# Start of pass_2: zeroing of the layer-0 tiles moved to the Vector engine, and the first tile fill issued in two parts

A Trainium2 kernel in raw Bass, reviewed for correctness before it was run.

## The reference

~~~python
import numpy as np
import jax
import jax.numpy as jnp
def _softmax(x, axis=-1):
    return jax.nn.softmax(x, axis=axis)
def _gelu(x):
    return jax.nn.gelu(x, approximate=True)
def _silu(x):
    return jax.nn.silu(x)
def _sigmoid(x):
    return jax.nn.sigmoid(x)
def _layernorm(x, axis=-1, eps=1e-5):
    m = jnp.mean(x, axis=axis, keepdims=True)
    v = jnp.var(x, axis=axis, keepdims=True)
    return (x - m) / jnp.sqrt(v + eps)
def _scatter_add(tgt, idx, src, axis=0):
    return tgt.at[idx].add(src)
def _segment_sum(src, seg, n):
    return jax.ops.segment_sum(src, seg, n)
kernel_name = 'mk_conv_preact_d2_conv_nhwc64_85dc10'
def setup_inputs(seed: int = 0):
    np.random.seed(seed)
    _w = jnp.asarray
    def _rec_inputs():
        import jax
        import jax.numpy as jnp
        _gk = jax.random.key(seed)
        x = -0.000125 + 0.9999 * jax.random.normal(jax.random.fold_in(_gk, 1), (8, 256, 256, 64), jnp.float32)
        return x
    x = _rec_inputs()
    def _L0_conv_setup():
        import jax, jax.numpy as jnp
        import numpy as np
        MODES = 16
        DIMS = 2
        WIDTH = 64
        key = jax.random.key(seed)
        k1, k2, k3, k4 = jax.random.split(key, 4)
        scale = 1.0 / (np.sqrt(2.0) * WIDTH * WIDTH)
        bound = np.sqrt(1.0 / WIDTH)
        x = jax.random.normal(k1, (8, 256, 256, WIDTH), dtype=jnp.float32)
        conv = scale * jax.random.normal(k2, (2, MODES, MODES, WIDTH, WIDTH), dtype=jnp.float32)
        skip_kernel = jax.random.uniform(k3, (WIDTH, WIDTH), minval=-bound, maxval=bound, dtype=jnp.float32)
        skip_bias = jax.random.uniform(k4, (WIDTH,), minval=-bound, maxval=bound, dtype=jnp.float32)
        return {'x': x, 'conv': conv, 'skip_kernel': skip_kernel, 'skip_bias': skip_bias}
    _L0_conv_all = _L0_conv_setup()
    _L0_conv_in = {k: v for k, v in _L0_conv_all.items() if k in ('conv', 'skip_kernel', 'skip_bias', )}
    del _L0_conv_all
    def _L1_conv_setup():
        import jax, jax.numpy as jnp
        import numpy as np
        def _complex_matmul_2d(a, w):
            wr, wi = (w[..., 0], w[..., 1])
            ar, ai = (jnp.real(a), jnp.imag(a))
            out_r = jnp.einsum('bixy,ioxy->boxy', ar, wr) - jnp.einsum('bixy,ioxy->boxy', ai, wi)
            out_i = jnp.einsum('bixy,ioxy->boxy', ai, wr) + jnp.einsum('bixy,ioxy->boxy', ar, wi)
            return out_r + 1j * out_i
        key = jax.random.key(seed)
        ks = jax.random.split(key, 5)
        B, M, N, C, NM = (16, 256, 256, 64, 32)
        x = jax.random.normal(ks[0], (B, M, N, C), dtype=jnp.float32)
        fw_scale = 1.0 / (C * C) ** 0.5 * 0.5
        fw1 = jax.random.normal(ks[1], (C, C, NM, NM, 2), dtype=jnp.float32) * fw_scale
        fw2 = jax.random.normal(ks[2], (C, C, NM, NM, 2), dtype=jnp.float32) * fw_scale
        W = jax.random.normal(ks[3], (C, C), dtype=jnp.float32) * (1.0 / C ** 0.5)
        b = jnp.zeros((C,), dtype=jnp.float32)
        return {'x': x, 'fw1': fw1, 'fw2': fw2, 'W': W, 'b': b}
    _L1_conv_all = _L1_conv_setup()
    _L1_conv_in = {k: v for k, v in _L1_conv_all.items() if k in ('fw1', 'fw2', 'W', 'b', )}
    del _L1_conv_all
    return {
        "x": x,
        "L0_conv_conv": _L0_conv_in["conv"],
        "L0_conv_skip_kernel": _L0_conv_in["skip_kernel"],
        "L0_conv_skip_bias": _L0_conv_in["skip_bias"],
        "L1_conv_fw1": _L1_conv_in["fw1"],
        "L1_conv_fw2": _L1_conv_in["fw2"],
        "L1_conv_W": _L1_conv_in["W"],
        "L1_conv_b": _L1_conv_in["b"],
    }
def reference(x, L0_conv_conv, L0_conv_skip_kernel, L0_conv_skip_bias, L1_conv_fw1, L1_conv_fw2, L1_conv_W, L1_conv_b):
    import jax
    import jax.numpy as jnp
    def _L0_conv_ref(x, conv, skip_kernel, skip_bias):
        import jax, jax.numpy as jnp
        import numpy as np
        MODES = 16
        DIMS = 2
        WIDTH = 64
        spatial = x.shape[-DIMS - 1:-1]
        w = conv[0] + 1j * conv[1]
        x_ft = jnp.fft.rfftn(x, axes=(-3, -2))
        x_ft_trunc = x_ft[..., :MODES, :MODES, :]
        out_trunc = jnp.einsum('bxyi,xyio->bxyo', x_ft_trunc, w)
        out_ft = jnp.zeros(x_ft.shape[:-1] + (WIDTH,), dtype=x_ft.dtype)
        out_ft = out_ft.at[..., :MODES, :MODES, :].set(out_trunc)
        spectral = jnp.fft.irfftn(out_ft, s=spatial, axes=(-3, -2))
        skip = x @ skip_kernel + skip_bias
        return spectral + skip
    def _L1_conv_ref(x, fw1, fw2, W, b):
        import jax, jax.numpy as jnp
        import numpy as np
        def _complex_matmul_2d(a, w):
            wr, wi = (w[..., 0], w[..., 1])
            ar, ai = (jnp.real(a), jnp.imag(a))
            out_r = jnp.einsum('bixy,ioxy->boxy', ar, wr) - jnp.einsum('bixy,ioxy->boxy', ai, wi)
            out_i = jnp.einsum('bixy,ioxy->boxy', ai, wr) + jnp.einsum('bixy,ioxy->boxy', ar, wi)
            return out_r + 1j * out_i
        B, M, N, C = x.shape
        nm = fw1.shape[2]
        O = fw1.shape[1]
        xt = jnp.transpose(x, (0, 3, 1, 2))
        scale_fwd = jnp.sqrt(jnp.asarray(M * N, dtype=jnp.float32))
        x_ft = jnp.fft.rfft2(xt, s=(M, N)) / scale_fwd
        a = x_ft[:, :, :nm, :nm]
        blk1 = _complex_matmul_2d(a, fw1)
        blk2 = _complex_matmul_2d(a, fw2)
        out_ft = jnp.zeros((B, O, N, M // 2 + 1), dtype=x_ft.dtype)
        out_ft = out_ft.at[:, :, :nm, :nm].set(blk1)
        out_ft = out_ft.at[:, :, N - nm:, :nm].set(blk2)
        out = jnp.fft.irfft2(out_ft, s=(N, M))
        scale_bwd = jnp.sqrt(jnp.asarray(N * (M // 2 + 1), dtype=jnp.float32))
        out = out / scale_bwd
        out = jnp.transpose(out, (0, 2, 3, 1))
        res = out @ W + b
        return jax.nn.relu(res + out)
    def _gn(v, G=32, eps=1e-5):
        B_, H_, W_, C_ = v.shape
        g = v.reshape(B_, H_, W_, G, C_ // G)
        m = jnp.mean(g, axis=(1, 2, 4), keepdims=True)
        s = jnp.var(g, axis=(1, 2, 4), keepdims=True)
        return ((g - m) / jnp.sqrt(s + eps)).reshape(v.shape)
    def _ln_c(v, eps=1e-6):
        m = jnp.mean(v, axis=-1, keepdims=True)
        s = jnp.var(v, axis=-1, keepdims=True)
        return (v - m) / jnp.sqrt(s + eps)
    def _ln_t(v, eps=1e-5):
        m = jnp.mean(v, axis=-1, keepdims=True)
        s = jnp.var(v, axis=-1, keepdims=True)
        return (v - m) / jnp.sqrt(s + eps)
    def _to_tokens(v):
        B_, H_, W_, C_ = v.shape
        return v.reshape(B_, H_ * W_, C_)
    def _from_tokens(t, like):
        return t.reshape(like.shape)
    x = x + _L0_conv_ref(_gn(x), L0_conv_conv, L0_conv_skip_kernel, L0_conv_skip_bias)
    x = x + _L1_conv_ref(_gn(x), L1_conv_fw1, L1_conv_fw2, L1_conv_W, L1_conv_b)
    return x
_drawn_inputs = setup_inputs
def setup_inputs(seed=0):
    import zlib
    import numpy as np
    out = dict(_drawn_inputs(seed))
    spreads = {'L1_conv_b': (0.0, 0.1)}
    factors = {'L0_conv_conv': 200.0, 'L1_conv_fw1': 200.0, 'L1_conv_fw2': 200.0, 'L1_conv_W': 200.0}
    for name, (base, spread) in spreads.items():
        noise = np.random.default_rng([zlib.crc32(name.encode()), seed]).standard_normal(out[name].shape)
        drawn = base * np.exp(spread * noise) if base else spread * noise
        out[name] = jnp.asarray(drawn.astype(out[name].dtype))
    for name, factor in factors.items():
        out[name] = (out[name] * factor).astype(out[name].dtype)
    return out
~~~

## The kernel before

This version passed the check below.

Parts that the change does not touch are left out, as marked.

~~~python
from contextlib import ExitStack
import numpy as np
import concourse.bass as bass
from concourse import mybir
F32 = mybir.dt.float32
F16 = mybir.dt.float16
ALU = mybir.AluOpType
ACT = mybir.ActivationFunctionType
AX = mybir.AxisListType
N = 256
C = 64
P = 128
HALVES = N // P
K0 = 16
K1 = 32
EPS = 1e-5
CW = 16
QUADS = 4
ROW_W = 8
TURN_C = 4
COLUMN_K = 8
KC = 4
OH = C // 2
class Memory:
    def __init__(self, nc):
        self.nc, self.stack = nc, ExitStack()
    def sb(self, name, shape, dt=F32):
        return self.stack.enter_context(self.nc.sbuf_tensor(name, shape, dt))
    def ps(self, name, shape, dt=F32):
        return self.stack.enter_context(self.nc.psum_tensor(name, shape, dt))
    def sem(self, name):
        return self.stack.enter_context(self.nc.semaphore(name))
# ... lines 33 to 36 left out
def pass_1(nc, B, x, modes, lent, gram, constants, rows_dft, cols_dft, eye):
    with Memory(nc) as m:
# ... lines 39 to 49 left out
        constants_landed = m.sem("constants_landed")
        high = m.sem("parts_high")
        low = m.sem("parts_low")
        parts_used = m.sem("parts_used")
        gram_taken = m.sem("gram_taken")
# ... lines 55 to 63 left out
        STEPS = P // CW
        HALF_STEPS = 2 * STEPS
        TURN_STEPS = C // (2 * TURN_C)
# ... lines 67 to 73 left out
        LAST = B - 1
# ... lines 75 to 81 left out
        def _(sp):
            with sp.Fori(0, B) as b:
                for t in range(STEPS):
                    for i in range(QUADS):
                        hh, blk = divmod(i, 2)
                        sp.wait_ge(low, (b * STEPS + t) * QUADS + i + 1)
                        sp.dma_start(
                            stage[t % 2][i][:, :, :],
# ... lines 90 to 94 left out
        def _(act):
            def split(b, t, i):
                act.wait_ge(landed[t % 2][i], 16 * (b * (STEPS // 2) + t // 2 + 1))
                if i == 0:
                    act.wait_ge(parts_used, b * STEPS + t + 1)
                nc.scalar.activation(parts[t % 2][:, i, :, 0:C], stage[t % 2][i][:, :, :], ACT.Copy).then_inc(high, 1)
            def take_rows(b, parity, t, lag):
                act.wait_ge(rows_ready, 2 * (b * STEPS + t) + 1)
# ... lines 103 to 150 left out
        def _(dve):
            dve.sem_inc(low, 2 * QUADS)
            dve.sem_inc(gram_taken, 1)
            dve.sem_inc(modes_taken, 2)
# ... lines 155 to 161 left out
            def split(b, t, i):
                dve.wait_ge(high, (b * STEPS + t) * QUADS + i + 1)
                v = parts[t % 2]
                nc.vector.tensor_tensor(v[:, i, :, C:2 * C], stage[t % 2][i][:, :, :], v[:, i, :, 0:C],
                                        ALU.subtract).then_inc(low, 1)
            def take_rows(b, parity, t, lag):
                dve.wait_ge(rows_ready, 2 * (b * STEPS + t) + 2)
# ... lines 169 to 220 left out
            take_modes(B - 1, True)
        @block.gpsimd
        def _(pool):
            for n, (dst, src) in enumerate(constants):
# ... lines 225 to 227 left out
        def _(pe):
            def row_products(b, t, half):
                pe.wait_ge(rows_taken[half], b * STEPS + t + 1)
                v = parts[t % 2]
                n = 0
                for hh in range(HALVES):
                    if half == 0:
                        pe.wait_ge(low, (b * STEPS + t) * QUADS + 2 * (hh + 1) + 2 * QUADS)
                    for p, q in ((0, 0), (0, 1), (1, 0)):
                        for blk in range(2):
# ... lines 238 to 243 left out
            def gram_products(b, t, half):
                if t == 0 and half == 0:
                    pe.wait_ge(gram_taken, b + 1)
                for w in range(half * ROW_W, (half + 1) * ROW_W):
                    for hh in range(HALVES):
                        first = (t, w, hh) == (0, 0, 0)
                        final = (t, w, hh) == (STEPS - 1, CW - 1, HALVES - 1)
                        for blk in range(2):
                            col = parts[t % 2][:, 2 * hh + blk, w, :]
# ... lines 253 to 288 left out
            def image(b, parity, lag, last):
                for t in range(STEPS):
                    for half in range(2):
# ... lines 292 to 294 left out
                        if lag and s < TURN_STEPS:
                            turn(b - 1, 1 - parity, s)
                        elif lag and s < TURN_STEPS + 4:
                            columns(b - 1, *divmod(s - TURN_STEPS, 2))
                        elif lag and s >= TURN_STEPS + 6:
                            turn_columns(b - 1, s - TURN_STEPS - 6)
            pe.sem_inc(turn_ready, 2 * TURN_STEPS)
# ... lines 302 to 314 left out
def norm_0(nc, B, gram, apply, planes_d, x1, fw, fw_first, fw_second, landed, w):
    MODES = K0 * K0
    MC = 64
    MB = 32
    XB = 8
    KH = K0 // 2
    with Memory(nc) as m:
# ... lines 322 to 330 left out
        A = m.sb("A", [P, B, C])
# ... lines 332 to 336 left out
        S = m.sb("S", [P, 2, KH, B, K0])
# ... lines 338 to 383 left out
        BANKS = MODES // MB
        PIECES = 2 * B
# ... lines 386 to 398 left out
        def _(sp):
# ... lines 400 to 414 left out
            sp.wait_ge(planes_stored, 16 * 8)
        @block.gpsimd
        def _(pool):
            for d, other in ((0, 1), (1, 0)):
                nc.gpsimd.memset(both[d * C:(d + 1) * C, :, :, other, :], 0.0).then_inc(both_zeroed, 1)
            for d, other in ((slice(0, C), 1), (slice(C, P), 0)):
                nc.gpsimd.memset(apply[d, :, :, :, other], 0.0).then_inc(zeroed, 1)
            pool.wait_ge(rstd_ready, 1)
            for q in range(2):
                dst, src, scale = input_modes(1, 1, q)
                for k in range(KH):
                    nc.gpsimd.tensor_tensor(dst[:, k], src[:, k], scale.unsqueeze(1).to_broadcast([C, K0, B]),
                                            ALU.mult).then_inc(input_pool, 1)
            pool.wait_ge(zeroed, 2)
            pool.wait_ge(both_ready, 4)
            for d in range(2):
                half = slice(d * C, (d + 1) * C)
                for part in range(2):
                    nc.gpsimd.tensor_copy(apply[half, :, part, :, d], both[half, part, :, d, :]).then_inc(apply_ready, 1)
            pool.wait_ge(apply_ready, 4)
            for t in range(6):
                pool.wait_ge(plane_taken, 2 * (t + 1))
                high, low = plane_slots(t)
                nc.gpsimd.tensor_tensor(low, planes[t % 2][:, :, :], high, ALU.subtract).then_inc(plane_split, 1)
                plane = t // 2
                if t % 2 == 1:
# ... lines 441 to 447 left out
        def _(act):
            for n in range(2):
                act.wait_ge(var_ready, n + 1)
                nc.scalar.activation(std[:, :], var[:, :], ACT.Sqrt).then_inc(std_ready, 1)
                if n == 1:
# ... lines 453 to 458 left out
                    break
                def high(t):
                    nc.scalar.activation(xm_parts[t % 2][:, 0, :], piece(t), ACT.Copy, scale=1 / 16).then_inc(xm_high, 1)
                high(0)
                high(1)
                for n, (d, r) in enumerate(((0, 1), (1, 0))):
                    act.wait_ge(rstd_ready, n + 1)
# ... lines 466 to 472 left out
                for t in range(PIECES):
                    act.wait_ge(U_ready, t + 1)
                    nc.scalar.activation(piece(t), ps_apply[t % 2][:, :], ACT.Copy).then_inc(U_taken, 1)
                    if t + 2 < PIECES:
                        high(t + 2)
                def take_plane(t):
                    act.wait_ge(plane_ready, t + 1)
# ... lines 480 to 487 left out
        def _(dve):
# ... lines 489 to 527 left out
            dve.wait_ge(both_zeroed, 2)
            halves = [slice(0, C), slice(C, P)]
            for d, half in enumerate(halves):
                ins = nc.vector.tensor_scalar(both[half, 0, :, d, :], A[half, :, :], 16.0, None, ALU.mult)
# ... lines 532 to 548 left out
            for d in range(2):
                rows = slice(d * C, (d + 1) * C)
                ins = nc.vector.scalar_tensor_tensor(out=mixed_in[rows, 0, d, :], in0=shift[rows, :], scalar=float(N),
                                                     in1=mixed_in[rows, 0, d, :], op0=ALU.mult, op1=ALU.add)
# ... lines 553 to 607 left out
        def _(pe):
# ... lines 609 to 660 left out
            for t in range(6):
# ... lines 662 to 669 left out
                for x in range(XB):
                    half = slice(q * C, (q + 1) * C)
                    last = nc.tensor.matmul(ps_plane[t % 2][0:B * K0, x, :],
                                            S[half, r, x, :, :].rearrange("c b y -> c (b y)"), w["eye"][half, half],
# ... lines 674 to 678 left out
ROWS = ROWS_1 + 2 * K0 - 1
S1 = slice(2, P, 4)
C1_AGAIN = slice(3, P, 4)
C0 = slice(0, P, 8)
S0 = slice(1, P - 8, 8)
C1_FIRST = P - 7
def spread(j, n):
    return slice(j, j + 8 * (n - 1) + 1, 8)
PARTS_IN = 8
def relay_part(copy, D, by_channel, n):
    part = slice(n * C // PARTS_IN, (n + 1) * C // PARTS_IN)
    v = by_channel[:, part, :]
    for dst, src in ((v[:, :, S1], D[:, SIN_1:ROWS_1, part]), (v[:, :, C1_AGAIN], D[:, COS_1 + 1:SIN_1, part]),
# ... lines 692 to 696 left out
PROJECT_SCALE = 1.0 / (N * float(np.sqrt(np.float32(N * (N // 2 + 1)))))
def mix_project(nc, B, x1, fw, weights, landed, planes_1, w):
    SL = 2
    MG = K1 // 4
    R = 2 * 2 * B
    PASSES = C // OH
    CHUNKS_1 = K1 // KC
    CHUNK_STEPS = PASSES * KC
    STEPS = CHUNKS_1 * CHUNK_STEPS
    LOADS = CHUNKS_1 * PASSES
    BANKS = 4
    FLUSH = 8
    HB = B // 2
# ... lines 710 to 737 left out
    with Memory(nc) as m:
        blocks = [m.sb(f"blocks{i}", [P, 2, 2, B, K1]) for i in range(KC)]
        mixed = [m.sb(f"mixed{i}", [P, MG, 2, C]) for i in range(KC)]
        T = [m.sb(f"mix_turned{i}", [P, 2, 2, B, K1]) for i in range(KC + 1)]
# ... lines 742 to 774 left out
        def row_pieces(blk, h):
            first, end = rows_of(blk)[0], rows_of(blk)[-1] + 1
            if h == 0:
                return slice(COS_1 + first, COS_1 + end), slice(0, end - first)
            skip = 1 if first == 0 else 0
            return slice(SIN_1 + first + skip - 1, SIN_1 + end - 1), slice(skip, end - first)
        def store(eng, blk, h, signal):
            eng.wait_ge(out_high, rows_done(blk))
# ... lines 783 to 792 left out
        def _(sp):
# ... lines 794 to 798 left out
            for i in range(2):
                sp.wait_ge(stored[i], stores_of(i))
        @block.gpsimd
        def _(pool):
            def place(slot):
                f = slot % KC % 2
                half = slice(f * C, (f + 1) * C)
                if slot >= KC:
                    pool.wait_ge(ready, slot // KC * CHUNK_STEPS - KC + slot % KC + 1)
                nc.gpsimd.tensor_copy(blocks[slot % KC][half, f, :, :, :].rearrange("p r b y -> p b r y"),
                                      x1[half, :, x_of(f, slot) // 2, :, :]).then_inc(placed_pool, 1)
            for i in range(KC):
                place(i)
                nc.gpsimd.memset(blocks[i][0:C, 1, :, :, :], 0.0).then_inc(zeroed_pool, 1)
            for slot in range(KC, K1):
                place(slot)
# ... lines 815 to 850 left out
        def _(dve):
            def place(slot):
                f = 1 - slot % KC % 2
                src = slice((1 - f) * C, (2 - f) * C)
                nc.vector.tensor_copy(blocks[slot % KC][f * C:(f + 1) * C, f, :, :, :].rearrange("p r b y -> p b r y"),
                                      x1[src, :, x_of(f, slot) // 2, :, :]).then_inc(placed_dve, 1)
# ... lines 857 to 878 left out
            for d in range(2):
                half = slice(d * C, (d + 1) * C)
                nc.vector.tensor_tensor(W_eye[half, :], w["W"][half, :], w["eye"][half, half], ALU.add).then_inc(table_cleared, 1)
            nc.vector.memset(table[:, :, :, :, :, :], 0.0).then_inc(table_cleared, 1)
            nc.vector.memset(first_y[:, :], 0.0).then_inc(table_cleared, 1)
            dve.wait_ge(table_cleared, 4)
            for f in range(2):
                for r in range(2):
                    for part in range(2):
                        for h in range(2):
                            half, g = slice(part * C, (part + 1) * C), (r + part + h) % 2
                            minus = (r, part) == (1, 1) if h == 0 else ((r, part) == (0, 0)) != (f == 1)
                            nc.vector.tensor_scalar(table[half, f, r, g, h, :], W_eye[half, :], -1.0 if minus else 1.0, None,
# ... lines 892 to 920 left out
                                                start=True, stop=True, tile_position=(0, 32 * j))
                last.then_inc(ready, 1)
            def turn(slot):
                chunk, k = divmod(slot, KC)
                pe.wait_ge(taken, chunk * CHUNK_STEPS + KC + k + 1 + BANKS)
                for i in range(2):
                    if slot >= 1:
                        pe.wait_ge(turn_taken, 2 * (slot - 1) + i + 1)
                    for g in range(MG // 2):
                        last = nc.tensor.transpose(ps_turn[i][:, g, :],
                                                   mixed[k][:, i * MG // 2 + g, :, :].rearrange("p w o -> p (w o)"), w["eye"][:, :])
                    last.then_inc(turn_ready, 1)
            def project(k):
                n = number[k]
                for f in terms(k):
                    pe.wait_ge(turn_taken, 2 * (slot_of(f, k) + 1))
                if n == 0:
                    pe.wait_ge(table_ready, 18)
                if n >= 2:
                    pe.wait_ge(out_low, n - 1)
                for bh in range(2):
                    pairs = [(f, r) for f in terms(k) for r in range(2)]
                    for f, r in pairs:
                        last = nc.tensor.matmul(
                            ps_out[n % 2][:, bh, :, :, :].rearrange("p g h c -> p (g h c)"),
                            turned(slot_of(f, k))[:, f, r, bh * HB:(bh + 1) * HB, :].rearrange("p b y -> p (b y)"),
                            table[:, f, r, :, :, :].rearrange("p g h c -> p (g h c)"), start=((f, r) == pairs[0]),
                            stop=((f, r) == pairs[-1] and k > 0))
                    if k == 0:
                        last = nc.tensor.matmul(ps_out[n % 2][:, bh, 0, 0, :], first_y[0:1, :], bias_n[0:1, :],
                                                start=False, stop=True)
                last.then_inc(out_ready, 1)
            for step in range(STEPS + 8):
                for k in project_at(step):
                    project(k)
                slot = turn_at(step)
                if slot is not None:
                    turn(slot)
                if step < STEPS:
                    mix(step)
WB = 128
BLOCKS = N // WB
COPIES = 7
W2 = 32
UW = 8
UNITS = W2 // UW
CHUNKS = HALVES * N // W2
U = CHUNKS * UNITS
UB = U // BLOCKS
X_SLOTS = 4
Y_SLOTS = 4
GC = 4
GROUPS_2 = C // GC
LAST_TABLES = ("eye", "waves_w", "waves_h1", "waves_h0")
TURN_GROUPS = 2
FIRST_PARTS = {"dve": (0, 2, 4, 6), "act": (1, 5), "pool": (3, 7)}
PARTS_2 = GROUPS_2 // TURN_GROUPS
TILE_SHAPE = [P, WB // UW, C, UW]
def pass_2(nc, B, x, y, apply, planes_0, planes_1, w):
    with Memory(nc) as m:
        high_tile = [m.sb(f"high_tile{t}", TILE_SHAPE, F16) for t in range(BLOCKS)]
        low_tile = [m.sb(f"low_tile{t}", TILE_SHAPE, F16) for t in range(BLOCKS)]
        tile_0 = [m.sb(f"tile_0{t}", TILE_SHAPE, F16) for t in range(BLOCKS)]
        x_in = [m.sb(f"x_in{i}", [P, W2, C]) for i in range(X_SLOTS)]
        D = m.sb("planes_in", [P, ROWS, C], F16)
        by_channel = m.sb("by_channel", [P, C, P], F16)
        turned = [m.sb(f"x_turned{i}", [P, 2, UW // 2, P], F16) for i in range(2)]
        relu = [m.sb(f"relu{i}", [P, UW, C]) for i in range(2)]
        y_out = [m.sb(f"y_out{i}", [P, W2, C]) for i in range(Y_SLOTS)]
        ps_col = [m.ps(f"ps_col{i}", [P, WB // UW, GC, UW]) for i in range(2)]
        ps_turn = [m.ps(f"ps_xt{i}", [P, UW // 2, P]) for i in range(2)]
        ps_y = [m.ps(f"ps_y{i}", [P, C, UW]) for i in range(2)]
        ps_wave = [m.ps(f"ps_wave{i}", [P, C, UW]) for i in range(2)]
        tiles_cleared = m.sem("tiles_cleared")
        planes_cleared = m.sem("planes_cleared")
        planes_landed = m.sem("planes_landed")
        first_turned = {eng: m.sem(f"first_planes_turned_{eng}") for eng in FIRST_PARTS}
        planes_turned = m.sem("planes_turned")
        col_ready = m.sem("col_ready")
        col_high = m.sem("col_high")
        col_taken = m.sem("col_taken")
        tiles_filled = m.sem("tiles_filled")
        x_landed = [m.sem(f"x_landed{i}") for i in range(X_SLOTS)]
        turn_ready = m.sem("x_turn_ready")
        turn_high = m.sem("x_turn_high")
        turn_split = m.sem("x_turn_split")
        wave_ready = m.sem("wave_ready")
# ... lines 1008 to 1012 left out
        def chunk_at(ch):
            return ch // HALVES, ch % HALVES
        def group_of(u):
            t, g = divmod(u, UB)
            return (t == 1, 1 - t, g) if g < GROUPS_2 else None
        def group_number(b, t, g):
            return (b * BLOCKS + t) * GROUPS_2 + g
        @block.sync
        def _(sp):
            def load(b, ch):
                wq, hh = chunk_at(ch)
                sp.wait_ge(turn_ready, (b * CHUNKS + ch + 1) * UNITS)
                sp.dma_start(x_in[ch % X_SLOTS][:, :, :],
                             x[bass.ds(b, 1), hh * P:(hh + 1) * P, wq * W2:(wq + 1) * W2, :]
                             .rearrange("o h w c -> h (o w) c")).then_inc(x_landed[ch % X_SLOTS], 16)
            def image(b, last):
                for ch in range(CHUNKS):
                    wq, hh = chunk_at(ch)
                    sp.wait_ge(y_done, b * U + (ch + 1) * UNITS + 2)
                    sp.dma_start(y[bass.ds(b, 1), hh * P:(hh + 1) * P, wq * W2:(wq + 1) * W2, :]
                                 .rearrange("o h w c -> h (o w) c"),
                                 y_out[ch % Y_SLOTS][:, :, :]).then_inc(y_stored[ch % Y_SLOTS], 16)
                    if ch + X_SLOTS < CHUNKS:
                        load(b, ch + X_SLOTS)
                    elif not last:
                        load(b + 1, ch + X_SLOTS - CHUNKS)
            for i in range(Y_SLOTS):
                sp.sem_inc(y_stored[i], 1)
            sp.wait_ge(planes_landed, 32)
            for n in range(X_SLOTS):
                load(0, n)
            for b in range(B):
                image(b, b == B - 1)
            for i in range(Y_SLOTS):
                sp.wait_ge(y_stored[i], 16 * B * CHUNKS // Y_SLOTS + 1)
        def columns_of(v, g):
            return v[:, :, g * GC:(g + 1) * GC, :].rearrange("p k c w -> p k (c w)")
        def column_bank(b, t, g):
            if (b, t) == (0, 0) and g % 4 >= 2:
                return ps_wave[g % 2][:, :, :].rearrange("p (k c) w -> p k c w", c=GC)
            return ps_col[g % 2]
        @block.gpsimd
        def _(pool):
            def load_planes(b):
                if b == 1:
                    for eng, mine in FIRST_PARTS.items():
                        pool.wait_ge(first_turned[eng], len(mine))
                elif b > 1:
                    pool.wait_ge(planes_turned, PARTS_2 * (b - 1))
                bh, at = b // 4, b % 4 * K1
                pool.dma_start(D[:, 0:ROWS_1, :].rearrange("p k c -> p (k c)"),
                             planes_1[bh, at:at + K1].rearrange("y q g k c -> (y q g) (k c)")).then_inc(planes_landed, 16)
                pool.dma_start(D[0:4 * K0, ROWS_1:, :].rearrange("p k c -> p (k c)"),
                             planes_0[b].rearrange("y q g k c -> (y q g) (k c)")).then_inc(planes_landed, 16)
            def fill_tiles(b, t):
                pool.wait_ge(col_taken, group_number(b, t, GROUPS_2 - 1) + 3)
                high, low, zero = high_tile[t], low_tile[t], tile_0[t]
                for dst, src in ((low[C1_AGAIN], high[S1]),
                                 (zero[spread(0, K0)], high[C0]), (zero[spread(1, K0 - 1)], high[S0]),
                                 (zero[spread(2, K0)], low[C0]), (zero[spread(3, K0 - 1)], low[S0]),
                                 (zero[spread(4, K0 - 1)], high[spread(8, K0 - 1)]), (zero[spread(5, K0 - 1)], high[S0])):
                    pool.dma_start(dst, src).then_inc(tiles_filled, 16)
            load_planes(0)
            nc.gpsimd.memset(tile_0[0][:, :, :, :], 0.0).then_inc(tiles_cleared, 1)
            pool.wait_ge(planes_cleared, 1)
            pool.wait_ge(planes_landed, 32)
            for n in FIRST_PARTS["pool"]:
                relay_part(nc.gpsimd.tensor_copy, D, by_channel, n).then_inc(first_turned["pool"], 1)
            nc.gpsimd.memset(tile_0[1][:, :, :, :], 0.0).then_inc(tiles_cleared, 1)
            pool.wait_ge(tiles_cleared, BLOCKS)
            fill_tiles(0, 0)
            for b in range(1, B):
                fill_tiles(b - 1, 1)
                load_planes(b)
                pool.wait_ge(planes_landed, 32 * (b + 1))
                pool.wait_ge(col_ready, group_number(b - 1, BLOCKS - 1, GROUPS_2 - 1) + 1)
                for n in range(PARTS_2):
                    relay_part(nc.gpsimd.tensor_copy, D, by_channel, n).then_inc(planes_turned, 1)
                fill_tiles(b, 0)
            fill_tiles(B - 1, 1)
        @block.scalar
        def _(act):
            def columns(b, t, g):
                act.wait_ge(col_ready, group_number(b, t, g) + 1)
                nc.scalar.activation(columns_of(high_tile[t], g),
                                     column_bank(b, t, g)[:, :, :, :].rearrange("p k c w -> p k (c w)"), ACT.Copy, scale=1 / 16).then_inc(col_high, 1)
            def split(b, u):
                act.wait_ge(turn_ready, b * U + u + 1 + X_SLOTS * UNITS)
                act.wait_ge(y_ready, b * U + u + 1)
                nc.scalar.activation(turned[u % 2][:, 0, :, :], ps_turn[u % 2][:, :, :], ACT.Copy).then_inc(turn_high, 1)
            def image(b, last):
                for u in range(U):
                    if u + 1 < U:
                        split(b, u + 1)
                    elif not last:
                        split(b + 1, 0)
                    act.wait_ge(wave_ready, b * U + u + 1)
                    act.wait_ge(y_done, b * U + u + 1)
                    nc.scalar.activation(relu[u % 2][:, :, :], ps_wave[u % 2][:, :, :].rearrange("p c w -> p w c"), ACT.Relu,
                                         scale=1 / 16).then_inc(relu_ready, 1)
                    if group_of(u):
                        ahead, t, g = group_of(u)
                        if not ahead:
                            columns(b, t, g)
                        elif not last:
                            columns(b + 1, t, g)
            def copy(dst, src):
                return nc.scalar.activation(dst, src, ACT.Copy)
            act.sem_inc(relu_ready, 2)
            act.wait_ge(planes_cleared, 1)
            act.wait_ge(planes_landed, 32)
            for g in range(GROUPS_2):
                if g in (0, 6):
                    relay_part(copy, D, by_channel, FIRST_PARTS["act"][g // 6]).then_inc(first_turned["act"], 1)
                columns(0, 0, g)
            split(0, 0)
            for b in range(B):
                image(b, b == B - 1)
        @block.vector
        def _(dve):
            dve.sem_inc(col_taken, 2)
            dve.sem_inc(turn_split, 2)
            dve.sem_inc(y_done, 2)
            def columns(b, t, g):
                dve.wait_ge(col_high, group_number(b, t, g) + 1)
                nc.vector.scalar_tensor_tensor(out=columns_of(low_tile[t], g), in0=column_bank(b, t, g)[:, :, :, :].rearrange("p k c w -> p k (c w)"),
                                               scalar=1 / 16, in1=columns_of(high_tile[t], g),
                                               op0=ALU.mult, op1=ALU.subtract).then_inc(col_taken, 1)
            def split(b, u):
                dve.wait_ge(turn_high, b * U + u + 1)
                v = turned[u % 2]
                nc.vector.tensor_tensor(v[:, 1, :, :], ps_turn[u % 2][:, :, :], v[:, 0, :, :],
                                        ALU.subtract).then_inc(turn_split, 1)
            def image(b, last):
                for u in range(U):
                    if u + 1 < U:
                        split(b, u + 1)
                    elif not last:
                        split(b + 1, 0)
                    ch, j = divmod(u, UNITS)
                    if group_of(u):
                        ahead, t, g = group_of(u)
                        if not ahead:
                            columns(b, t, g)
                        elif not last:
                            columns(b + 1, t, g)
                    if j == 0:
                        dve.wait_ge(y_stored[ch % Y_SLOTS], b * (16 * CHUNKS // Y_SLOTS) + 16 * (ch // Y_SLOTS) + 1)
                    dve.wait_ge(relu_ready, b * U + u + 3)
                    dve.wait_ge(y_ready, b * U + u + 3)
                    nc.vector.scalar_tensor_tensor(out=y_out[ch % Y_SLOTS][:, j * UW:(j + 1) * UW, :],
                                                   in0=ps_y[u % 2][:, :, :].rearrange("p c w -> p w c"), scalar=1 / 16,
                                                   in1=relu[u % 2][:, :, :],
                                                   op0=ALU.mult, op1=ALU.add).then_inc(y_done, 1)
            nc.vector.memset(D[4 * K0:, ROWS_1:, :], 0.0).then_inc(planes_cleared, 1)
            dve.wait_ge(planes_cleared, 1)
            dve.wait_ge(planes_landed, 32)
            for g in range(GROUPS_2):
                for n in {0: (0, 2), 2: (4,), 6: (6,)}.get(g, ()):
                    relay_part(nc.vector.tensor_copy, D, by_channel, n).then_inc(first_turned["dve"], 1)
                columns(0, 0, g)
            split(0, 0)
            for b in range(B):
                image(b, b == B - 1)
        @block.tensor
        def _(pe):
            pe.sem_inc(turn_ready, X_SLOTS * UNITS)
            pe.sem_inc(y_ready, 2)
            def turn(b, u):
                ch, j = divmod(u, UNITS)
                if j == 0:
                    pe.wait_ge(x_landed[ch % X_SLOTS], 16 * (b * (CHUNKS // X_SLOTS) + ch // X_SLOTS + 1))
                pe.wait_ge(turn_split, b * U + u + 1)
                for k in range(UW // 2):
                    at = j * UW + 2 * k
                    last = nc.tensor.transpose(ps_turn[u % 2][:, k, :], x_in[ch % X_SLOTS][:, at:at + 2, :]
                                               .rearrange("p w c -> p (w c)"), w["eye"][:, :])
                last.then_inc(turn_ready, 1)
            def columns(b, t, g):
                if (b, t) != (0, 0):
                    pe.wait_ge(col_taken, group_number(b, t, g) + 1)
                elif g >= 4:
                    pe.wait_ge(col_taken, g - 1)
                if t == 0 and g % TURN_GROUPS == 0:
                    n = g // TURN_GROUPS
                    if b == 0:
                        for eng, mine in FIRST_PARTS.items():
                            if n in mine:
                                pe.wait_ge(first_turned[eng], mine.index(n) + 1)
                    else:
                        pe.wait_ge(planes_turned, PARTS_2 * (b - 1) + n + 1)
                for c in range(GC):
                    for q in range(2):
                        last = nc.tensor.matmul(column_bank(b, t, g)[:, :, c, :], by_channel[:, g * GC + c, :],
                                                w["waves_w"][:, q, t * WB:(t + 1) * WB], start=(q == 0), stop=(q == 1))
                last.then_inc(col_ready, 1)
            def image(b, last):
                for u in range(U):
                    ch, j = divmod(u, UNITS)
                    wq, hh = chunk_at(ch)
                    t = u // UB
                    w0 = wq * W2 + j * UW - t * WB
                    high, low, zero = (v[t][:, w0 // UW, :, :] for v in (high_tile, low_tile, tile_0))
                    if u + 1 < U:
                        turn(b, u + 1)
                    elif not last:
                        turn(b + 1, 0)
                    if u % UB == 0:
                        pe.wait_ge(tiles_filled, 16 * COPIES * (b * BLOCKS + t + 1))
                    pe.wait_ge(relu_ready, b * U + u + 1)
                    for q, v in enumerate((high, low)):
                        mm = nc.tensor.matmul(ps_wave[u % 2][:, :, :], w["waves_h1"][:, hh, q, :], v,
                                              start=(q == 0), stop=(q == 1))
                    mm.then_inc(wave_ready, 1)
                    pe.wait_ge(y_done, b * U + u + 1)
                    nc.tensor.matmul(ps_y[u % 2][:, :, :], w["waves_h0"][:, hh, :], zero, start=True, stop=False)
                    if group_of(u):
                        ahead, tt, g = group_of(u)
                        if not ahead:
                            columns(b, tt, g)
                        elif not last:
                            columns(b + 1, tt, g)
                    pe.wait_ge(turn_split, b * U + u + 3)
                    for k in range(UW // 2):
                        for n, (p, q) in enumerate(((0, 0), (0, 1), (1, 0))):
                            mm = nc.tensor.matmul(
                                ps_y[u % 2][:, :, 2 * k:2 * k + 2], turned[u % 2][:, p, k, :],
                                apply[:, bass.ds(b, 1), q, :, :].rearrange("p o c w -> p (o c) w"),
                                start=False, stop=(n == 2 and k == UW // 2 - 1))
                    mm.then_inc(y_ready, 1)
            for g in range(GROUPS_2):
                columns(0, 0, g)
            turn(0, 0)
            for b in range(B):
                image(b, b == B - 1)
def dft_constants():
    def parts(a):
        hi = a.astype(np.float16)
        return np.stack([hi, (a - hi).astype(np.float16)], -2)
    def angle(n, k):
        return 2 * np.pi * ((n[:, None] * k[None, :]) % N) / N
    t = {}
    n = np.arange(N)
    a = angle(n, np.arange(K1))
    cos, sin = np.cos(a), np.sin(a)
    e = np.concatenate([cos, -sin], 1)
    t["rows_dft"] = parts(e.reshape(HALVES, P, 2 * K1).transpose(1, 0, 2))
    e = np.stack([np.concatenate([cos, -sin], 1), np.concatenate([sin, cos], 1)], 1)
    t["cols_dft"] = e.reshape(HALVES, P, 2, 2 * K1).transpose(1, 0, 2, 3).astype(np.float32)
    a = angle(np.arange(K1), n)
    weight = np.where(np.arange(K1) > 0, 2.0, 1.0)[:, None]
    e = np.concatenate([weight * np.cos(a), -weight * np.sin(a)], 0)
    t["waves_w"] = parts(np.stack([e, e], 0).reshape(2, 2, K1, N).transpose(2, 0, 1, 3).reshape(P, N))
    k = np.arange(K1 + 1)
    a = angle(k, n).reshape(K1 + 1, HALVES, P)
    rows = parts(np.concatenate([np.cos(a), -np.sin(a[1:])], 0))
    high, low = rows[:, :, 0], rows[:, :, 1]
    e = np.zeros((P, HALVES, 2, P), np.float16)
    e[C1_FIRST] = high[COS_1][:, None]
    e.reshape(P // 8, 8, HALVES, 2, P)[:, 4:6] = high[COS_1 + 1:SIN_1].reshape(P // 8, 2, HALVES, 1, P)
    e[S1] = high[SIN_1:][:, :, None]
    e[C1_AGAIN, :, 0], e[C1_AGAIN, :, 1] = low[COS_1 + 1:SIN_1], low[SIN_1:]
    t["waves_h1"] = e
    high, low = (np.concatenate([v[:K0], v[SIN_1:SIN_1 + K0 - 1]], 0) for v in (high, low))
    e = np.zeros((P, HALVES, P), np.float16)
    for j in (0, 2):
        e[spread(j, K0)], e[spread(j + 1, K0 - 1)] = high[:K0], high[K0:]
    e[spread(4, K0 - 1)], e[spread(5, K0 - 1)] = low[1:K0], low[K0:]
    t["waves_h0"] = e
    eye = np.eye(P, dtype=np.float32)
# ... lines 1283 to 1290 left out
def two_fourier_layers(nc, x, conv, skip_kernel, skip_bias, fw1, fw2, W, bias, y, tables):
    B = x.shape[0]
    scratch = {}
    for name, shape, dt in (("planes_0", (B, K0, 2, 2, ROWS - ROWS_1, C), F16),
                            ("planes_1", (2, P, 2, 2, ROWS_1, C), F16)):
        scratch[name] = nc.dram_tensor(name, shape, dt, kind="Internal").ap()
# ... lines 1297 to 1324 left out
def kernel(x, L0_conv_conv, L0_conv_skip_kernel, L0_conv_skip_bias, L1_conv_fw1, L1_conv_fw2, L1_conv_W, L1_conv_b):
# ... lines 1326 to 1331 left out
    def take(name, a, kind="ExternalInput"):
        a = np.ascontiguousarray(a)
        arrays[name] = a
        return nc.dram_tensor(name, a.shape, mybir.dt.from_np(a.dtype), kind=kind).ap()
    args = [take(f"in_{name}", a) for name, a in given.items()]
    tables = {name: take(f"table_{name}", a) for name, a in dft_constants().items()}
    y = nc.dram_tensor("out_y", np.shape(x), F32, kind="ExternalOutput").ap()
# ... lines 1339 to 1341 left out
~~~

## The change

The start of `pass_2` is shortened so that the first output matmuls can begin earlier. The two `tile_0` memsets move from GpSimd to the Vector engine, ahead of its plane relay work, so GpSimd goes straight to its own relay parts. The first fill of block 0 is split into units 0 to 3 and units 4 to 15. The Tensor engine starts image 0 once the small part is in and waits for the rest only when it reaches unit 4.

~~~diff
--- before.py
+++ after.py
@@ -960,8 +960,9 @@
                     mix(step)
 WB = 128
 BLOCKS = N // WB
 COPIES = 7
+FIRST_UNITS = 4
 W2 = 32
 UW = 8
 UNITS = W2 // UW
 CHUNKS = HALVES * N // W2
@@ -1063,25 +1064,24 @@
                 pool.dma_start(D[:, 0:ROWS_1, :].rearrange("p k c -> p (k c)"),
                              planes_1[bh, at:at + K1].rearrange("y q g k c -> (y q g) (k c)")).then_inc(planes_landed, 16)
                 pool.dma_start(D[0:4 * K0, ROWS_1:, :].rearrange("p k c -> p (k c)"),
                              planes_0[b].rearrange("y q g k c -> (y q g) (k c)")).then_inc(planes_landed, 16)
-            def fill_tiles(b, t):
+            def fill_tiles(b, t, units=slice(0, WB // UW)):
                 pool.wait_ge(col_taken, group_number(b, t, GROUPS_2 - 1) + 3)
-                high, low, zero = high_tile[t], low_tile[t], tile_0[t]
+                high, low, zero = (v[t][:, units, :, :] for v in (high_tile, low_tile, tile_0))
                 for dst, src in ((low[C1_AGAIN], high[S1]),
                                  (zero[spread(0, K0)], high[C0]), (zero[spread(1, K0 - 1)], high[S0]),
                                  (zero[spread(2, K0)], low[C0]), (zero[spread(3, K0 - 1)], low[S0]),
                                  (zero[spread(4, K0 - 1)], high[spread(8, K0 - 1)]), (zero[spread(5, K0 - 1)], high[S0])):
                     pool.dma_start(dst, src).then_inc(tiles_filled, 16)
             load_planes(0)
-            nc.gpsimd.memset(tile_0[0][:, :, :, :], 0.0).then_inc(tiles_cleared, 1)
             pool.wait_ge(planes_cleared, 1)
             pool.wait_ge(planes_landed, 32)
             for n in FIRST_PARTS["pool"]:
                 relay_part(nc.gpsimd.tensor_copy, D, by_channel, n).then_inc(first_turned["pool"], 1)
-            nc.gpsimd.memset(tile_0[1][:, :, :, :], 0.0).then_inc(tiles_cleared, 1)
             pool.wait_ge(tiles_cleared, BLOCKS)
-            fill_tiles(0, 0)
+            fill_tiles(0, 0, slice(0, FIRST_UNITS))
+            fill_tiles(0, 0, slice(FIRST_UNITS, WB // UW))
             for b in range(1, B):
                 fill_tiles(b - 1, 1)
                 load_planes(b)
                 pool.wait_ge(planes_landed, 32 * (b + 1))
@@ -1164,8 +1164,10 @@
                                                    in0=ps_y[u % 2][:, :, :].rearrange("p c w -> p w c"), scalar=1 / 16,
                                                    in1=relu[u % 2][:, :, :],
                                                    op0=ALU.mult, op1=ALU.add).then_inc(y_done, 1)
             nc.vector.memset(D[4 * K0:, ROWS_1:, :], 0.0).then_inc(planes_cleared, 1)
+            nc.vector.memset(tile_0[0][:, :, :, :], 0.0).then_inc(tiles_cleared, 1)
+            nc.vector.memset(tile_0[1][:, :, :, :], 0.0).then_inc(tiles_cleared, 1)
             dve.wait_ge(planes_cleared, 1)
             dve.wait_ge(planes_landed, 32)
             for g in range(GROUPS_2):
                 for n in {0: (0, 2), 2: (4,), 6: (6,)}.get(g, ()):
@@ -1216,10 +1218,12 @@
                     if u + 1 < U:
                         turn(b, u + 1)
                     elif not last:
                         turn(b + 1, 0)
-                    if u % UB == 0:
-                        pe.wait_ge(tiles_filled, 16 * COPIES * (b * BLOCKS + t + 1))
+                    if (b, u) == (0, 0):
+                        pe.wait_ge(tiles_filled, 16 * COPIES)
+                    elif u % UB == 0 or (b, u) == (0, HALVES * FIRST_UNITS):
+                        pe.wait_ge(tiles_filled, 16 * COPIES * (b * BLOCKS + t + 2))
                     pe.wait_ge(relu_ready, b * U + u + 1)
                     for q, v in enumerate((high, low)):
                         mm = nc.tensor.matmul(ps_wave[u % 2][:, :, :], w["waves_h1"][:, hh, q, :], v,
                                               start=(q == 0), stop=(q == 1))
~~~

## The check

The check is the build for the chip, then a run in the instruction-level simulator with its race detector on. The run must end, and the outputs must be finite and agree with the reference within bounds. The ways it can end:

A. it passes
B. a data race: two accesses to the same memory (SBUF, PSUM or DRAM) that nothing orders, a PSUM bank conflict among them
C. a semaphore race: a wait that different increments can meet, or an increment or clear that is not ordered with a wait and can change what the wait sees
D. deadlock or hang: instructions wait on each other for ever, whether the build finds the cycle, the simulator stops, or the run times out
E. NaN or inf turns up in an output or on the way
F. wrong values: finite, but they differ from the reference by more than the check allows
G. a read of memory that was never written or still holds another tile's data, or an access out of bounds
H. the build refuses the kernel: no space, an operand or instruction that the hardware rules do not allow, or a check of the builder such as low-precision accumulation
I. the chip stops the program with an error

## The review, before the run

**Index split.** `U` = 64, `UB` = 32, `CHUNKS` = 16 and `UNITS` = 4. For `u` = 0..7, `wq` is 0 and `w0 // UW` runs over 0..3 for both halves. At `u` = 8, `wq` becomes 1 and the unit is 4. So `HALVES * FIRST_UNITS` = 8 is the right step for the second wait.

**Totals on `tiles_filled`.** Each `fill_tiles` call adds 7 × 16 = 112, and there is now one extra call.
- Image 0 waits for 112 at `u` = 0, 224 at `u` = 8 and 336 at `u` = 32.
- Image 1 starts at 112 × (2 + 0 + 2) = 448, which is four calls.
- The totals match, so no wait is unreachable.

**Which increments can meet each wait (least trusted place).** The two first fills are issued back to back:

`fill_tiles(0, 0, slice(0, FIRST_UNITS))`
`fill_tiles(0, 0, slice(FIRST_UNITS, WB // UW))`

- Both begin with the same `col_taken` wait: 15 + 3 = 18, from two seed increments plus 16 groups. The second call therefore never holds GpSimd.
- Fourteen DMAs can be in flight on one semaphore, worth 224, while the Tensor engine runs `pe.wait_ge(tiles_filled, 16 * COPIES)`, that is 112.
- Any mix of completions worth 112 releases it. For example, six copies of the small part and one of the large part would do, or partial counts from many.
- The Trainium skill's DMA page says that completion is not FIFO per issuing engine, and that two in-flight DMAs sharing a semaphore can satisfy a wait meant for the first. It advises one semaphore per in-flight slot.
- Sharing the GpSimd queue does not repair this. The 112 wait does not prove that units 0..3 of `low` and `zero` have landed before the matmuls read them.

**Why the old code was clean.** Only one group of seven could be outstanding at a wait. `fill_tiles(0, 1)` needs `col_taken` ≥ 34, so `columns(0, 1, 15)` must have run at `u` = 15, after the Tensor engine passed its block-0 wait. The same argument still covers the new waits:
- The 224 wait at `u` = 8 comes before `u` = 15, so fill (0,1) cannot reach it.
- Fill (1,0) needs columns produced at `u` = 47, after the 336 wait.
- Only the first threshold is ambiguous. Elsewhere, `x_landed` and `y_stored` keep one semaphore per slot, which avoids this case.

**Other places checked.**
- `tiles_cleared`: two Vector increments against `pool.wait_ge(tiles_cleared, BLOCKS)`, placed before the fills. Safe.
- The Vector memsets come before every Vector wait, so moving them creates no cycle.
- The memsets start as early as the existing `D` memset, so reuse of earlier phases' memory looks no worse than before.
- Zero rows that no copy covers reach the Tensor engine through `tiles_cleared`, then the GpSimd fill, then `tiles_filled`. This holds once the last link is sound.
- Fill sources: `col_taken` ≥ 18 covers the Vector low parts and, through `col_high`, the ACT high parts.
- The later fill touches units 4..15 while the Tensor engine reads 0..3, so those addresses are disjoint.
- Rewrites of block 0's `high_tile` and `low_tile` for image 1 start at `u` = 32, after the 224 and 336 waits.
- Slicing an access pattern again, as in `low[C1_AGAIN]`, follows the `v[:, :, S1]` usage in `relay_part`. Partition counts are unchanged, and each partition still holds a contiguous run.
- No new SBUF or PSUM, no new operand form, and no change to numerics.
- `u` = 8 cannot hang: the second fill waits on nothing that the Tensor engine does after `u` = 0.

The arithmetic balances, but the 112 threshold does not identify its increments. A race detector should report the semaphore first. It might instead report the dependent tile read as a data race. If same-queue DMAs were treated as ordered, the version would pass.

A 12%, B 8%, C 75%, D 1%, E 0.5%, F 1.5%, G 1%, H 0.5%, I 0.5%.

Forecast: C.

## The result

The version failed with a semaphore race.

~~~text
SemaphoreRace: PE (I-17900) waits for semaphore $190 tiles_filled >= 112, which can be met by Pool (I-10393) (incremented it to 16), Pool (I-10394) (incremented it to 32), Pool (I-10395) (incremented it to 48), Pool (I-10396) (incremented it to 64), Pool (I-10397) (incremented it to 80), Pool (I-10398) (incremented it to 96), Pool (I-10399) (incremented it to 112) and also by Pool (I-10398) (incremented it to 96), Pool (I-10399) (incremented it to 112), Pool (I-10401) (incremented it to 128), Pool (I-10402) (incremented it to 144), Pool (I-10403) (incremented it to 160), Pool (I-10404) (incremented it to 176), Pool (I-10405) (incremented it to 192): on hardware the wait may pass after either.
~~~

## The repair

A later version passed the same check. Against the failing version:

~~~diff
--- before.py
+++ after.py
@@ -994,18 +994,19 @@
         ps_wave = [m.ps(f"ps_wave{i}", [P, C, UW]) for i in range(2)]
         tiles_cleared = m.sem("tiles_cleared")
         planes_cleared = m.sem("planes_cleared")
         planes_landed = m.sem("planes_landed")
         first_turned = {eng: m.sem(f"first_planes_turned_{eng}") for eng in FIRST_PARTS}
         planes_turned = m.sem("planes_turned")
         col_ready = m.sem("col_ready")
         col_high = m.sem("col_high")
         col_taken = m.sem("col_taken")
+        first_filled = m.sem("first_tiles_filled")
         tiles_filled = m.sem("tiles_filled")
         x_landed = [m.sem(f"x_landed{i}") for i in range(X_SLOTS)]
         turn_ready = m.sem("x_turn_ready")
         turn_high = m.sem("x_turn_high")
         turn_split = m.sem("x_turn_split")
         wave_ready = m.sem("wave_ready")
         relu_ready = m.sem("relu_ready")
         y_ready = m.sem("y_ready")
         y_done = m.sem("y_done")
@@ -1059,33 +1060,33 @@
                     for eng, mine in FIRST_PARTS.items():
                         pool.wait_ge(first_turned[eng], len(mine))
                 elif b > 1:
                     pool.wait_ge(planes_turned, PARTS_2 * (b - 1))
                 bh, at = b // 4, b % 4 * K1
                 pool.dma_start(D[:, 0:ROWS_1, :].rearrange("p k c -> p (k c)"),
                              planes_1[bh, at:at + K1].rearrange("y q g k c -> (y q g) (k c)")).then_inc(planes_landed, 16)
                 pool.dma_start(D[0:4 * K0, ROWS_1:, :].rearrange("p k c -> p (k c)"),
                              planes_0[b].rearrange("y q g k c -> (y q g) (k c)")).then_inc(planes_landed, 16)
-            def fill_tiles(b, t, units=slice(0, WB // UW)):
+            def fill_tiles(b, t, units=slice(0, WB // UW), signal=None):
                 pool.wait_ge(col_taken, group_number(b, t, GROUPS_2 - 1) + 3)
                 high, low, zero = (v[t][:, units, :, :] for v in (high_tile, low_tile, tile_0))
                 for dst, src in ((low[C1_AGAIN], high[S1]),
                                  (zero[spread(0, K0)], high[C0]), (zero[spread(1, K0 - 1)], high[S0]),
                                  (zero[spread(2, K0)], low[C0]), (zero[spread(3, K0 - 1)], low[S0]),
                                  (zero[spread(4, K0 - 1)], high[spread(8, K0 - 1)]), (zero[spread(5, K0 - 1)], high[S0])):
-                    pool.dma_start(dst, src).then_inc(tiles_filled, 16)
+                    pool.dma_start(dst, src).then_inc(signal or tiles_filled, 16)
             load_planes(0)
             pool.wait_ge(planes_cleared, 1)
             pool.wait_ge(planes_landed, 32)
             for n in FIRST_PARTS["pool"]:
                 relay_part(nc.gpsimd.tensor_copy, D, by_channel, n).then_inc(first_turned["pool"], 1)
             pool.wait_ge(tiles_cleared, BLOCKS)
-            fill_tiles(0, 0, slice(0, FIRST_UNITS))
+            fill_tiles(0, 0, slice(0, FIRST_UNITS), first_filled)
             fill_tiles(0, 0, slice(FIRST_UNITS, WB // UW))
             for b in range(1, B):
                 fill_tiles(b - 1, 1)
                 load_planes(b)
                 pool.wait_ge(planes_landed, 32 * (b + 1))
                 pool.wait_ge(col_ready, group_number(b - 1, BLOCKS - 1, GROUPS_2 - 1) + 1)
                 for n in range(PARTS_2):
                     relay_part(nc.gpsimd.tensor_copy, D, by_channel, n).then_inc(planes_turned, 1)
                 fill_tiles(b, 0)
@@ -1214,21 +1215,21 @@
                     wq, hh = chunk_at(ch)
                     t = u // UB
                     w0 = wq * W2 + j * UW - t * WB
                     high, low, zero = (v[t][:, w0 // UW, :, :] for v in (high_tile, low_tile, tile_0))
                     if u + 1 < U:
                         turn(b, u + 1)
                     elif not last:
                         turn(b + 1, 0)
                     if (b, u) == (0, 0):
-                        pe.wait_ge(tiles_filled, 16 * COPIES)
+                        pe.wait_ge(first_filled, 16 * COPIES)
                     elif u % UB == 0 or (b, u) == (0, HALVES * FIRST_UNITS):
-                        pe.wait_ge(tiles_filled, 16 * COPIES * (b * BLOCKS + t + 2))
+                        pe.wait_ge(tiles_filled, 16 * COPIES * (b * BLOCKS + t + 1))
                     pe.wait_ge(relu_ready, b * U + u + 1)
                     for q, v in enumerate((high, low)):
                         mm = nc.tensor.matmul(ps_wave[u % 2][:, :, :], w["waves_h1"][:, hh, q, :], v,
                                               start=(q == 0), stop=(q == 1))
                     mm.then_inc(wave_ready, 1)
                     pe.wait_ge(y_done, b * U + u + 1)
                     nc.tensor.matmul(ps_y[u % 2][:, :, :], w["waves_h0"][:, hh, :], zero, start=True, stop=False)
                     if group_of(u):
                         ahead, tt, g = group_of(u)
~~~

## Which parts matter

Each of these was run through the same check:

- only the part of the repair at lines 1003 to 1003 (from `tiles_filled = m.sem("tiles_filled")`) of the failing version: failed with a semaphore race, as before
- only the part of the repair at lines 1068 to 1068 (from `def fill_tiles(b, t, units=slice(0, WB // UW)):`) of the failing version: failed with a semaphore race, as before
- the repair without its part at lines 1075 to 1075 (from `pool.dma_start(dst, src).then_inc(tiles_filled, 16)`) of the failing version: deadlocked ("DeadlockException: Deadlock detected! / simulate(): machine quiescent with 6 timeline(s) still parked — deadlock: /   core 0 I-10409: parked on SemWait { wait: SyncWait { sync_type: semaphore, id: 189, ant_name: Some("col_taken"), wait_mode: sem_ge_imm, wait_value: Some(34), wait_reg: None }, receive_overhead_ns: 8 }")
- the repair without its part at lines 1082 to 1082 (from `fill_tiles(0, 0, slice(0, FIRST_UNITS))`) of the failing version: deadlocked ("DeadlockException: Deadlock detected! / simulate(): machine quiescent with 6 timeline(s) still parked — deadlock: /   core 0 I-10409: parked on SemWait { wait: SyncWait { sync_type: semaphore, id: 189, ant_name: Some("col_taken"), wait_mode: sem_ge_imm, wait_value: Some(34), wait_reg: None }, receive_overhead_ns: 8 }")
- the repair without its part at lines 1223 to 1225 (from `pe.wait_ge(tiles_filled, 16 * COPIES)`) of the failing version: deadlocked ("DeadlockException: Deadlock detected! / simulate(): machine quiescent with 6 timeline(s) still parked — deadlock: /   core 0 I-10409: parked on SemWait { wait: SyncWait { sync_type: semaphore, id: 189, ant_name: Some("col_taken"), wait_mode: sem_ge_imm, wait_value: Some(34), wait_reg: None }, receive_overhead_ns: 8 }")

## Why

**The fault.** Two consecutive fills share one semaphore, and one wait is set at the total of the first alone:

`fill_tiles(0, 0, slice(0, FIRST_UNITS))`
`fill_tiles(0, 0, slice(FIRST_UNITS, WB // UW))`

Each call issues seven DMAs from GpSimd. Every DMA ends in `.then_inc(tiles_filled, 16)`, so each call is worth 112. The only wait in the helper is on `col_taken`. For both calls its value is 15 + 3 = 18, so once the first call has passed it, the second passes at once. Nothing makes GpSimd wait for the first seven copies, and all fourteen can be in flight, worth 224.

The Tensor engine meanwhile starts image 0 with `pe.wait_ge(tiles_filled, 16 * COPIES)`, which is 112. That number is meant to say that the first call has landed, but any seven of the fourteen increments reach it.

**The message, counted out.**
- I-10393 to I-10399 take the semaphore from 0 to 112. They are the seven copies of the first call.
- I-10401 to I-10405 take it to 192. They are the first five copies of the second call.
- The alternative set is I-10398, I-10399 and those five: 7 × 16 = 112.
- In that case the first five copies of the first call are missing: `low[C1_AGAIN]` and the `zero` rows of `spread(0, …)` to `spread(3, …)`. The matmuls after the wait read exactly those tiles.

**What removes it.** The repair gives the first call its own semaphore. Four edits act together:
- the new `first_filled` semaphore;
- the `signal` argument, used in `.then_inc(signal or tiles_filled, 16)`;
- the call that passes `first_filled`;
- the wait `pe.wait_ge(first_filled, 16 * COPIES)`, with `+ 2` lowered to `+ 1` for the other waits.

This is a cure. Only seven DMAs ever increment `first_filled`, so 112 can only mean all seven. On `tiles_filled` the waits are now 112 at `u` = 8, 224 at `u` = 32 and 336 at the start of image 1. At `u` = 8 only the second call can be outstanding, because `fill_tiles(0, 1)` needs `col_taken` at 31 + 3 = 34, and its last group is issued by the Tensor engine at `u` = 15.

**What the partial runs show.** Adding only the semaphore, or only the new signature, changes no increment and no wait, and the race stayed. The other three runs deadlocked, and the code gives the cycle:
- Without the new `then_inc`, or without passing `first_filled`, nothing increments `first_filled`. The Tensor engine stops at that wait at `u` = 0, before the block-1 `columns` call of the same trip.
- Without the changed waits, the second call supplies 112, so `u` = 0 passes. At `u` = 8 the Tensor engine waits for 224, before that trip's `columns`. Groups 0 to 7 of block 1 bring `col_taken` to at most 26.
- In both cases GpSimd has passed the two first fills and is parked in `fill_tiles(0, 1)` at `col_taken` ≥ 34, as printed. That needs `columns` calls that lie behind the Tensor engine's stopped wait.

**No part in it.** Moving the memsets to the Vector engine and slicing the tiles by `units` inside `fill_tiles` are untouched by the repair and pass with it.

**Not settled.** The runs do not show why the checker printed this pair of sets among the possible ones, or whether the simulated values would have been wrong. Holding GpSimd on `tiles_filled` ≥ 112 between the two calls should also order them (not run).

## On a chip

Yes, it could do harm: the first output matmuls could read `low` and `zero` rows before their copies land, giving finite but wrong values at the start of image 0 with no error. The Trainium skill's DMA page supports this: nothing orders DMAs across the 16 DMA engines, and it reports stale reads in one trn2 test program in which two in-flight DMAs shared one semaphore. What the rows would hold rests on the code (the memset, and the low parts already written by `columns`), and no chip run of this kernel is shown.

## The review in hindsight

The review was right and named both the letter and the wait. The deciding step was to work out `col_taken` for both calls and see that it is the same number, 18, so that "The second call therefore never holds GpSimd". From there it set "Fourteen DMAs can be in flight on one semaphore, worth 224" against a wait for 112.

It did not stop at the balance of totals, which comes out even here and hides the fault. It also asked why the old code was clean, and found the guard in `col_taken` ≥ 34 at `u` = 15. That argument cleared the 224 and 336 waits and left the 112 wait as the only ambiguous one, which is the wait the tool named. Its example mix, six small copies and one large, differs from the printed one, two and five, but rests on the same arithmetic.

## What to carry to other kernels

When one group of DMAs is split into two parts so that a consumer can start early, check whether both parts can be in flight at once on the same semaphore. If they can, a threshold equal to the first part's total does not mean that the first part has landed, even though all totals balance and the same engine issued both. Give each part its own semaphore, and change the increments, the early wait and the later thresholds together: here three incomplete versions of that change deadlocked and two kept the race.
